# A change to a kernel

A Trainium2 kernel in Tile for eight cores. Each change is traced through the code before it is run; then its result is given, and at the end why.

## The inputs

From the reference program:

~~~python
kernel_name = 'mk_seq_preln_d1_jaxref_r4_5abbea'
~~~

The reference program's inputs, by name, type and shape, before any split over the cores:

~~~text
L0_attn_x: bfloat16 [4, 2048, 256]
L0_attn_Wq_down: bfloat16 [256, 1024]
L0_attn_Wk_down: bfloat16 [256, 1024]
L0_attn_Wv_down: bfloat16 [256, 1024]
L0_attn_Wq_up_c: bfloat16 [64, 8]
L0_attn_Wq_up_e: bfloat16 [64, 8]
L0_attn_Wk_up_c: bfloat16 [64, 8]
L0_attn_Wk_up_e: bfloat16 [64, 8]
L0_attn_Wv_up: bfloat16 [64, 16]
L0_attn_Wc: bfloat16 [256, 256]
L0_ffn_Wr: bfloat16 [256, 8]
L0_ffn_br: bfloat16 [8]
L0_ffn_W1: bfloat16 [8, 256, 512]
L0_ffn_b1: bfloat16 [8, 512]
L0_ffn_W2: bfloat16 [8, 512, 256]
L0_ffn_b2: bfloat16 [8, 256]
~~~

## The kernel

This version passes the check below.

~~~python
import ml_dtypes
import numpy as np
import concourse.bass as bass
import concourse.tile as tile
from concourse import mybir
from concourse.libnrt import PhysicalAddress, get_dma_mask_from_physical, logical_to_physical_core_id
from concourse.kernels.custom_comms.operand import DstId, remote_transfer
F32 = mybir.dt.float32
FR = mybir.dt.float32r
BF = mybir.dt.bfloat16
U32 = mybir.dt.uint32
ALU = mybir.AluOpType
ACT = mybir.ActivationFunctionType
ET = mybir.EngineType
AX = mybir.AxisListType
T = 2048
C = 256
NCH = 4
PIECES = ((0, 512), (512, 512), (1024, 512), (1536, 256), (1792, 256))
NH = 8
E = 8
SCALE = 0.25
BUDGET = 1200
CAP = 1700
EPS = 1e-5
SHIFT = (25.0, 50.0, 50.0, 50.0)
def input_shard_spec():
    return {
        "L0_attn_x": (("core_a", "core_b"), None, None),
        "L0_attn_Wq_down": (None, "hbm"),
        "L0_attn_Wk_down": (None, "hbm"),
        "L0_attn_Wv_down": (None, "hbm"),
    }
def _consts():
    dim = 8
    inv = 1.0 / 10000.0 ** (np.arange(0, dim, 2, dtype=np.float64) / dim)
    fr = np.arange(T, dtype=np.float64)[:, None] * inv[None, :]
    emb = np.concatenate([fr, fr], -1)
    cos, sin = np.cos(emb).T, np.sin(emb).T
    tab = np.zeros((32, T), np.float32)
    tab[0:8] = 1.0
    tab[8:16] = cos
    tab[16:24:2] = -sin[0::2]
    tab[17:24:2] = sin[1::2]
    tab[24] = 1.0
    tab = np.tile(tab, (4, 1)).astype(np.float32)
    ident = np.eye(128, dtype=np.float32)
    summ = np.zeros((128, 128), np.float32)
    for h in range(4):
        o = 32 * h
        for d in range(8):
            summ[o + d, o + d] = 1
            for a in (8, 16):
                for b in (8, 16):
                    summ[o + a + d, o + b + d] = 1
        summ[o + 24, o + 24] = 1
    even = (np.arange(128) % 2 == 0).astype(np.float32)[:, None]
    iota = np.tile(np.arange(8, dtype=np.float32), (128, 1))
    add = np.zeros((128, 8), np.float32)
    for h in range(4):
        for j in range(NCH):
            add[32 * h + 24, j] = -SHIFT[j] / SCALE
        add[32 * h + 24, 4] = 1.0
    pk = np.concatenate([ident, summ, iota, add, even], 1)
    return tab, np.ascontiguousarray(pk), ident.astype(ml_dtypes.bfloat16)
def kernel(tc, ins, outs):
    nc = tc.nc
    K = Kernel(tc, ins, outs)
    K.emit()
class Ring:
    def __init__(self, pool, n, name):
        self.pool, self.n, self.name, self.k = pool, n, name, 0
    def tile(self, shape, dtype, name):
        self.k = (self.k + 1) % self.n
        return self.pool.tile(shape, dtype, name=f"{self.name}{self.k}")
class Kernel:
    def __init__(self, tc, ins, outs):
        self.tc, self.nc, self.ins, self.out = tc, tc.nc, ins, outs[0]
    def emit(self):
        tc = self.tc
        with (
            tc.sbuf_pool(name="const", bufs=1) as self.cp,
            tc.sbuf_pool(name="work", bufs=2) as self.wp,
            tc.sbuf_pool(name="ppool", bufs=4) as self.ptp,
            tc.sbuf_pool(name="hpool", bufs=3) as self.hp,
            tc.psum_pool(name="sps", bufs=1) as sps,
            tc.psum_pool(name="pvps", bufs=1) as self.pvps,
            tc.psum_pool(name="misc", bufs=1) as mps,
        ):
            cp = self.cp
            self.sps = Ring(sps, 5, "sps")
            self.mps = Ring(mps, 2, "mps")
            self.yr = [cp.tile([128, 2, n // 2], BF, name=f"yr{i}") for i, (_, n) in enumerate(PIECES)]
            self.gat = [cp.tile([128, 8, n], BF, name=f"gat{i}") for i, (_, n) in enumerate(PIECES)]
            shared = [t[:] for t in self.yr + self.gat]
            with tc.collective(replica_groups=[list(range(8))], shared_outs=shared, sems=2 * len(PIECES)) as self.cc:
                with tc.manual_schedule(engines={ET.PE, ET.Activation, ET.DVE}):
                    self.body()
    def loads(self):
        nc, cp, ins = self.nc, self.cp, self.ins
        tab, pk, idb = _consts()
        tabd = nc.inline_tensor(tab)
        pkd = nc.inline_tensor(pk)
        idd = nc.inline_tensor(idb)
        x = ins["L0_attn_x"]
        self.xt = [cp.tile([128, 4, C], BF, name=f"xt{c}") for c in range(NCH)]
        self.pk = cp.tile([128, 273], F32, name="pk")
        self.idb = cp.tile([128, 128], BF, name="idb")
        self.tab, self.wd, self.up = {}, {}, {}
        def ldx(c):
            nc.sync.dma_start(self.xt[c][:], x[0, c * 512:(c + 1) * 512, :].rearrange("(t p) c -> p t c", p=128))
        def ldt(c):
            self.tab[c] = self.wp.tile([128, 512], F32, name="tab")
            nc.sync.dma_start(self.tab[c][:], tabd[:, c * 512:(c + 1) * 512])
        self.ldt = ldt
        def ldw(n, eng):
            t = self.wd[n] = cp.tile([128, 2, 512], BF, name=f"wd{n}")
            eng.dma_start(t[:], ins[f"L0_attn_W{n}_down"].rearrange("(a p) l -> p a l", p=128))
            t = self.up[n] = cp.tile([128, 16], BF, name=f"up{n}")
            parts = ((0, 8, f"L0_attn_W{n}_up_c"), (8, 16, f"L0_attn_W{n}_up_e")) if n != "v" else ((0, 16, "L0_attn_Wv_up"),)
            for lo, hi, name in parts:
                for half in range(2):
                    eng.dma_start(t[64 * half:64 * half + 64, lo:hi], ins[name][:, :])
        nc.scalar.dma_start(self.idb[:], idd[:, :])
        ldx(0)
        ldw("k", nc.scalar)
        ldw("q", nc.sync)
        nc.gpsimd.dma_start(self.pk[:], pkd[:, :])
        ldt(0)
        ldw("v", nc.sync)
        for c in range(1, 4):
            ldx(c)
        self.wc = cp.tile([128, 2, C], BF, name="wc")
        nc.sync.dma_start(self.wc[:], ins["L0_attn_Wc"].rearrange("(a p) c -> p a c", p=128))
        self.wr = cp.tile([128, 2, E], BF, name="wr")
        nc.sync.dma_start(self.wr[:], ins["L0_ffn_Wr"].rearrange("(a p) e -> p a e", p=128))
        self.br_b = cp.tile([128, E], BF, name="br_b")
        nc.sync.dma_start(self.br_b[:], ins["L0_ffn_br"][:].partition_broadcast(128))
        self.b1r = cp.tile([32, 128], BF, name="b1r")
        nc.sync.dma_start(self.b1r[:], ins["L0_ffn_b1"].rearrange("e (b f) -> (e b) f", f=128))
        self.b2 = cp.tile([E, C], BF, name="b2")
        nc.sync.dma_start(self.b2[:], ins["L0_ffn_b2"][:, :])
        self.w1 = [cp.tile([128, 2, 512], BF, name=f"w1_{e}") for e in range(E)]
        self.w2 = [cp.tile([128, 4, C], BF, name=f"w2_{e}") for e in range(E)]
        for e in range(E):
            nc.sync.dma_start(self.w1[e][:], ins["L0_ffn_W1"][e].rearrange("(a p) f -> p a f", p=128))
            nc.sync.dma_start(self.w2[e][:], ins["L0_ffn_W2"][e].rearrange("(b p) c -> p b c", p=128))
        par = nc.sync.partition_id() % 2
        self.xres = []
        for i, (q0, n) in enumerate(PIECES):
            t = cp.tile([128, n // 256, C], BF, name=f"xres{i}")
            v = x[0, q0:q0 + n, :].rearrange("(h t p) c -> p h t c", h=2, p=128)
            nc.sync.dma_start(t[:].unsqueeze(1), v[:, bass.ds(par, 1), :, :])
            self.xres.append(t)
    def warm(self, n):
        if not hasattr(self, "wz"):
            self.wz = self.cp.tile([128, 512], BF, name="wz")
            self.nc.gpsimd.memset(self.wz[:], 0.0)
        for _ in range(n):
            ps = self.mps.tile([128, 512], F32, name="mps")
            self.nc.tensor.matmul(ps[:], self.wz[:, 0:128], self.wz[:], start=True, stop=True)
    def setup(self):
        nc, cp = self.nc, self.cp
        pk = self.pk
        self.v = cp.tile([128, 16, NH, 32], BF, name="v")
        self.iota = pk[:, 256:264]
        self.addv = pk[:, 264:272]
        self.upx = {n: cp.tile([128, 64 if n != "v" else 32], BF, name=f"upx{n}") for n in "kqv"}
        for n in "kqv":
            nc.gpsimd.memset(self.upx[n][:], 0.0)
        self.mhalf = cp.tile([128, 4], F32, name="mhalf")
        nc.gpsimd.memset(self.mhalf[:], -0.5)
        self.base = cp.tile([128, 2], F32, name="base")
        nc.gpsimd.memset(self.base[:], float(np.exp(np.float64(1.0))))
        self.idr = cp.tile([128, 128], FR, name="idr")
        self.summ = cp.tile([128, 128], FR, name="summ")
        self.we = {}
        self.b1t = cp.tile([128, 32], F32, name="b1t")
    def upx_fill(self, n):
        nc, t, u = self.nc, self.upx[n], self.up[n]
        for half in range(2):
            r = slice(64 * half, 64 * half + 64)
            if n == "v":
                nc.vector.tensor_copy(t[r, 16 * half:16 * half + 16], u[r, :])
            else:
                o = 32 * half
                nc.vector.tensor_copy(t[r, o:o + 16], u[r, 0:16])
                nc.vector.tensor_copy(t[r, o + 16:o + 24:2], u[r, 9:16:2])
                nc.vector.tensor_copy(t[r, o + 17:o + 24:2], u[r, 8:16:2])
    def fold_a(self, n):
        nc = self.nc
        wt = self.hp.tile([128, 2, 4, 128], BF, name="h")
        ps = self.sps.tile([128, 2, 4, 128], BF, name="sps")
        for a in range(2):
            for hp in range(4):
                nc.tensor.transpose(ps[:, a, hp, :], self.wd[n][:, a, hp * 128:hp * 128 + 128], self.idb[:])
        nc.scalar.copy(wt[:], ps[:])
        return wt
    def fold_b(self, n, wt):
        nc = self.nc
        w = 64 if n != "v" else 32
        we = self.we[n] = self.cp.tile([128, 2, 4 * w], FR, name=f"we{n}")
        ps2 = self.sps.tile([128, 2, 4, w], F32, name="sps")
        for a in range(2):
            for hp in range(4):
                nc.tensor.matmul(ps2[:, a, hp, :], wt[:, a, hp, :], self.upx[n][:], start=True, stop=True)
        nc.scalar.copy(we[:], ps2[:].rearrange("p a h w -> p a (h w)"))
    def setup_b1(self):
        nc, cp = self.nc, self.cp
        ps = self.mps.tile([128, 32], BF, name="mps")
        nc.tensor.transpose(ps[:], self.b1r[:], self.idb[0:32, 0:32])
        nc.vector.tensor_copy(self.b1t[:], ps[:])
        self.nb1 = cp.tile([128, 32], F32, name="nb1")
        nc.vector.tensor_scalar(self.nb1[:], ps[:], -1.0, None, op0=ALU.mult)
        self.b2m = cp.tile([E, C], FR, name="b2m")
        self.b2e = cp.tile([E, C], FR, name="b2e")
        bm = cp.tile([128, E, 4, E], BF, name="bm")
        nc.gpsimd.memset(bm[:], 0.0)
        for e in range(E):
            nc.gpsimd.tensor_copy(bm[:, e, :, e], self.b1t[:, 4 * e:4 * e + 4])
        yield -4000
        ps = self.mps.tile([E, C], F32, name="mps")
        for e in range(E):
            for f in range(4):
                nc.tensor.matmul(ps[:], bm[:, e, f, :], self.w2[e][:, f, :], start=(e == 0 and f == 0), stop=(e == E - 1 and f == 3))
        nc.vector.tensor_tensor(self.b2e[:], ps[:], self.b2[:], op=ALU.add)
        nc.vector.scalar_tensor_tensor(self.b2m[:], ps[:], self.pk[0:E, 272:273], self.b2[:], op0=ALU.mult, op1=ALU.add)
        yield 4200
    def prep_x1(self, c):
        nc, wp = self.nc, self.wp
        xt = self.xt[c]
        st = wp.tile([128, 4, 6], F32, name="st")
        mv = wp.tile([128, 4, 2], F32, name="mv")
        for t in range(4):
            nc.vector.bn_stats(st[:, t, :], xt[:, t, :])
        for t in range(4):
            nc.vector.bn_aggr(mv[:, t, :], st[:, t, :])
        rs = wp.tile([128, 4], F32, name="rs")
        ve = wp.tile([128, 4], F32, name="ve")
        nc.vector.tensor_scalar(ve[:], mv[:, :, 1], EPS, None, op0=ALU.add)
        nc.gpsimd.tensor_tensor(rs[:], ve[:], self.mhalf[:], op=ALU.pow)
        return mv, rs
    def prep_x2(self, c, mv, rs):
        nc = self.nc
        xn = self.cp.tile([128, 4, C], FR, name="xn")
        for t in range(4):
            nc.vector.tensor_scalar(xn[:, t, :], self.xt[c][:, t, :], mv[:, t, 0:1], rs[:, t:t + 1], op0=ALU.subtract, op1=ALU.mult)
        return xn
    def prep_x3(self, c, xn):
        nc = self.nc
        xT = self.wp.tile([128, 2, 512], FR, name="xT")
        self.xT[c] = xT
        for a in range(2):
            ps = self.mps.tile([128, 512], F32, name="mps")
            for t in range(4):
                nc.tensor.matmul(ps[:, t * 128:t * 128 + 128], xn[:, t, a * 128:a * 128 + 128], self.idr[:], start=True, stop=True)
            if c == 0 and a == 0:
                nc.scalar.copy(xT[:, a, :], ps[:])
            else:
                nc.vector.tensor_copy(xT[:, a, :], ps[:])
            yield 520
    def prep_v(self, c):
        nc = self.nc
        ps = self.mps.tile([128, 4, 128], F32, name="mps")
        for t in range(4):
            for a in range(2):
                nc.tensor.matmul(ps[:, t, :], self.xT[c][:, a, t * 128:t * 128 + 128], self.we["v"][:, a, :], start=(a == 0), stop=(a == 1))
        nc.vector.tensor_copy(self.v[:, c * 4:c * 4 + 4, :, 0:16], ps[:].rearrange("p t (h d) -> p t h d", d=16))
        yield 1000
    def prep_qk(self, c, g):
        nc = self.nc
        self.q[c, g] = self.cp.tile([128, 512], FR, name=f"q{c}_{g}")
        self.k[c, g] = self.cp.tile([128, 512], FR, name=f"k{c}_{g}")
        kp = self.wp.tile([128, 512], FR, name="kp")
        for n, dst, col in (("k", kp, 4), ("q", self.q[c, g], c)):
            ps = self.mps.tile([128, 512], F32, name="mps")
            for a in range(2):
                nc.tensor.matmul(ps[:], self.we[n][:, a, g * 128:g * 128 + 128], self.xT[c][:, a, :], start=(a == 0), stop=(a == 1))
            nc.vector.scalar_tensor_tensor(dst[:], ps[:], self.addv[:, col:col + 1], self.tab[c][:], op0=ALU.add, op1=ALU.mult)
            yield 520
        ps = self.mps.tile([128, 512], F32, name="mps")
        nc.tensor.matmul(ps[:], self.summ[:], kp[:], start=True, stop=True)
        if c == 0 and g == 0:
            nc.scalar.copy(self.k[c, g][:], ps[:])
        else:
            nc.vector.tensor_copy(self.k[c, g][:], ps[:])
        yield 260
    def prep(self, c):
        self.ldt(c)
        mv, rs = self.prep_x1(c)
        yield -3500
        xn = self.prep_x2(c, mv, rs)
        yield -1200
        yield from self.prep_x3(c, xn)
        yield from self.prep_qk(c, 0)
        yield from self.prep_v(c)
        yield from self.prep_qk(c, 1)
    def scores(self, st):
        nc = self.nc
        g, q0, n = st["g"], st["q0"], st["n"]
        q, qo = self.q[q0 // 512, g], q0 % 512
        p = st["p"] = self.ptp.tile([128, 4, 512], BF, name="p")
        tot = sum(w for _, _, w, _ in st["segs"])
        pss = [self.sps.tile([128, 512], F32, name="sps") for _ in range(4)]
        for kb, off, w, col in st["segs"]:
            kc = (kb % 4) * 128
            for h in range(4):
                r = slice(32 * h, 32 * h + 32)
                nc.tensor.matmul(pss[h][:, col:col + w], self.k[kb // 4, g][r, kc:kc + 128], q[r, qo + off:qo + n], start=True, stop=True)
        for h in range(4):
            nc.scalar.activation(p[:, h, 0:tot], pss[h][:, 0:tot], ACT.Exp, scale=SCALE)
            if h % 2 == 1:
                for kb, off, w, col in st["segs"]:
                    if kb * 128 >= q0:
                        v = p[:, h - 1:h + 1, col:col + 128]
                        nc.gpsimd.affine_select(v, v, pattern=[[0, 2], [1, 128]], compare_op=ALU.is_ge, fill=0.0, base=0, channel_multiplier=-1)
    def pvmm(self, st):
        nc = self.nc
        g, n = st["g"], st["n"]
        if st["first"]:
            self.pv = self.pvps.tile([128, 512], F32, name="pv")
        for z, (kb, off, w, col) in enumerate(st["segs"]):
            for h in range(4):
                nc.tensor.matmul(self.pv[32 * h:32 * h + 32, off:n], self.v[:, kb, 4 * g + h, :], st["p"][:, h, col:col + w],
                                 start=st["first"] and z == 0, stop=st["last"] and z == len(st["segs"]) - 1, skip_group_check=True)
    def attn_pv_out(self, i, g):
        n = PIECES[i][1]
        pvs = self.wp.tile([128, 512], FR, name="kp")
        self.nc.vector.tensor_copy(pvs[:, 0:n], self.pv[:, 0:n])
        if g == 0:
            self.y[i] = self.wp.tile([128, 4, 2, 4, 16], BF, name="y")
        return pvs
    def attn_norm(self, i, g, pvs):
        nc = self.nc
        nq = PIECES[i][1] // 128
        ps = self.mps.tile([128, 4, 4, 32], F32, name="mps")
        for qt in range(nq):
            nc.tensor.matmul(ps[:, qt].rearrange("p h d -> p (h d)"), pvs[:, qt * 128:qt * 128 + 128], self.idr[:], start=True, stop=True)
        r = self.rr[:, i, g, 0:nq]
        nc.vector.reciprocal(r, ps[:, 0:nq, :, 16])
        nc.vector.tensor_tensor(self.y[i][:, 0:nq, g, :, :], ps[:, 0:nq, :, 0:16], r.unsqueeze(3).broadcast_to([128, nq, 4, 16]), op=ALU.mult)
        yield 520
    def attn_out(self, i):
        tc, nc = self.tc, self.nc
        n = PIECES[i][1]
        y = self.y[i]
        ps = self.mps.tile([128, 512], BF, name="mps")
        for qt in range(n // 128):
            nc.tensor.transpose(ps[:, qt * 128:qt * 128 + 128], y[:, qt].rearrange("p g h d -> p (g h d)"), self.idb[:])
        yT = self.cp.tile([128, 2, n // 2], BF, name=f"yT{i}")
        nc.vector.tensor_copy(yT[:], ps[:, 0:n].rearrange("p (a b) -> p a b", a=2))
        cc, dst = self.cc, self.yr[i]
        sem = cc.sems[i]
        for arm in tc.SwitchCoreId([ET.Pool], n=128):
            first = arm.logical - arm.logical % 8
            r = arm.logical % 8
            me = arm.pa.phys
            peer = logical_to_physical_core_id(first + (r ^ 1), arm.node_id_4, trn_type="TRN2")
            tr = []
            for to, half, eng in ((me, r % 2, 0x00FF), (peer, 1 - r % 2, 0xFF00)):
                pa = PhysicalAddress.from_phys(to)
                tr.append(remote_transfer(
                    dst_ids=[DstId(rid=pa.rid, pnc=pa.pnc)],
                    dma_engine_mask=get_dma_mask_from_physical(me, to) & eng,
                    remote_sem=sem.sem, src=yT[:, half, :], dst=dst[:, r % 2, :]))
            cc.remote_dma_fused(tr)
        cc.wait_inc(sem, 16, acquire=[dst[:]])
    def post(self, i):
        nc, wp, hp = self.nc, self.wp, self.hp
        q0, nq = PIECES[i]
        tail = i == len(PIECES) - 1
        T2 = nq // 256
        n = nq // 2
        yr = self.yr[i]
        x2 = wp.tile([128, 2, C], F32, name="x2")
        st = wp.tile([128, 2, 6], F32, name="st2")
        mv = wp.tile([128, 2, 2], F32, name="mv2")
        ps = self.mps.tile([128, 2, C], F32, name="mps")
        for t in range(T2):
            for s in range(2):
                nc.tensor.matmul(ps[:, t, :], yr[:, s, t * 128:t * 128 + 128], self.wc[:, s, :], start=(s == 0), stop=(s == 1))
        nc.vector.tensor_tensor(x2[:, 0:T2], ps[:, 0:T2], self.xres[i][:], op=ALU.add)
        for t in range(T2):
            nc.vector.bn_stats(st[:, t, :], x2[:, t, :])
        for t in range(T2):
            nc.vector.bn_aggr(mv[:, t, :], st[:, t, :])
        rs = wp.tile([128, 2], F32, name="rs2")
        ve = wp.tile([128, 2], F32, name="ve2")
        nc.vector.tensor_scalar(ve[:, 0:T2], mv[:, 0:T2, 1], EPS, None, op0=ALU.add)
        nc.gpsimd.tensor_tensor(rs[:, 0:T2], ve[:, 0:T2], self.mhalf[:, 0:T2], op=ALU.pow)
        if tail:
            self.warm(7)
        yield -3000
        xn = wp.tile([128, 2, C], BF, name="xn2")
        for t in range(T2):
            nc.vector.tensor_scalar(xn[:, t, :], x2[:, t, :], mv[:, t, 0:1], rs[:, t:t + 1], op0=ALU.subtract, op1=ALU.mult)
        yield -1000
        ps = self.mps.tile([128, 2, 256], BF, name="mps")
        for a in range(2):
            for t in range(T2):
                nc.tensor.transpose(ps[:, a, t * 128:t * 128 + 128], xn[:, t, a * 128:a * 128 + 128], self.idb[:])
        xT = wp.tile([128, 2, 256], BF, name="xT2")
        nc.vector.tensor_copy(xT[:, :, 0:n], ps[:, :, 0:n])
        yield -1000
        self.push(f"moe{i}", self.moe(i, x2, xT))
    def moe(self, i, x2, xT):
        nc, wp, hp = self.nc, self.wp, self.hp
        q0, nq = PIECES[i]
        tail = i == len(PIECES) - 1
        T2 = nq // 256
        n = nq // 2
        gt = wp.tile([128, 2, E], F32, name="gt")
        gb = wp.tile([128, 2, E], BF, name="gb")
        def router():
            ps = self.mps.tile([128, 2, E], F32, name="mps")
            for t in range(T2):
                for a in range(2):
                    nc.tensor.matmul(ps[:, t, :], xT[:, a, t * 128:t * 128 + 128], self.wr[:, a, :], start=(a == 0), stop=(a == 1))
            lg = wp.tile([128, 2, E], F32, name="lg")
            nc.vector.tensor_tensor(lg[:, 0:T2], ps[:, 0:T2], self.br_b[:].unsqueeze(1).broadcast_to([128, T2, E]), op=ALU.add)
            mx = wp.tile([128, 2, 8], F32, name="mx")
            ix = wp.tile([128, 2, 8], U32, name="ix")
            for t in range(T2):
                nc.vector.max_with_indices(mx[:, t, :], ix[:, t, :], lg[:, t, :])
            fx = wp.tile([128, 2, 2], F32, name="fx")
            nc.vector.tensor_copy(fx[:, 0:T2], ix[:, 0:T2, 0:2])
            d = wp.tile([128, 2], F32, name="d")
            nc.vector.tensor_tensor(d[:, 0:T2], mx[:, 0:T2, 1], mx[:, 0:T2, 0], op=ALU.subtract)
            ee = wp.tile([128, 2], F32, name="ee")
            nc.gpsimd.tensor_tensor(ee[:, 0:T2], self.base[:, 0:T2], d[:, 0:T2], op=ALU.pow)
            yield 0
            wv = wp.tile([128, 2, 2], F32, name="wv")
            nc.vector.tensor_scalar(d[:, 0:T2], ee[:, 0:T2], 1.0, None, op0=ALU.add)
            nc.vector.reciprocal(wv[:, 0:T2, 0], d[:, 0:T2])
            nc.vector.tensor_tensor(wv[:, 0:T2, 1], wv[:, 0:T2, 0], ee[:, 0:T2], op=ALU.mult)
            g1 = wp.tile([128, 2, E], F32, name="g1")
            for t in range(T2):
                nc.vector.tensor_scalar(g1[:, t, :], self.iota, fx[:, t, 0:1], wv[:, t, 0:1], op0=ALU.is_equal, op1=ALU.mult)
                nc.vector.tensor_scalar(gt[:, t, :], self.iota, fx[:, t, 1:2], wv[:, t, 1:2], op0=ALU.is_equal, op1=ALU.mult)
            nc.vector.tensor_tensor(gt[:, 0:T2], gt[:, 0:T2], g1[:, 0:T2], op=ALU.add)
            nc.vector.tensor_copy(gb[:, 0:T2], gt[:, 0:T2])
            yield 0
        acc = x2
        og = self.cp.tile([128, T2, C], BF, name=f"og{i}")
        def bias():
            ps = self.mps.tile([E, 2, 128], BF, name="mps")
            for t in range(T2):
                nc.tensor.transpose(ps[:, t, :], gb[:, t, :], self.idb[:])
            gT = wp.tile([E, 2, 128], FR, name="gT")
            nc.vector.tensor_copy(gT[:, 0:T2], ps[:, 0:T2])
            yield 130
            ps = self.mps.tile([128, 2, C], F32, name="mps")
            for t in range(T2):
                nc.tensor.matmul(ps[:, t, :], gT[:, t, :], (self.b2m if tail else self.b2e)[:], start=True, stop=True)
            nc.vector.tensor_tensor(acc[:, 0:T2], ps[:, 0:T2], x2[:, 0:T2], op=ALU.add)
            yield 260
        F = 512 // n
        def up(e):
            h = hp.tile([128, 4, 256], BF, name="h")
            for f0 in range(0, 4, F):
                ps = self.mps.tile([128, F, n], F32, name="mps")
                for u in range(F):
                    f = f0 + u
                    for a in range(2):
                        nc.tensor.matmul(ps[:, u, :], self.w1[e][:, a, f * 128:f * 128 + 128], xT[:, a, 0:n], start=(a == 0), stop=(a == 1))
                if tail and e % 2 == 1:
                    for u in range(F):
                        f = f0 + u
                        nc.scalar.activation(h[:, f, 0:n], ps[:, u, :], ACT.Relu, bias=self.b1t[:, e * 4 + f:e * 4 + f + 1])
                else:
                    b = self.nb1[:, e * 4 + f0:e * 4 + f0 + F].unsqueeze(2).broadcast_to([128, F, n])
                    nc.vector.tensor_tensor(h[:, f0:f0 + F, 0:n], ps[:], b, op=ALU.max)
                yield 520
            hs[e] = h
        def down(e):
            h = hs.pop(e)
            dst = og if e == E - 1 else acc
            for t in range(T2):
                ps = self.mps.tile([128, C], F32, name="mps")
                for f in range(4):
                    nc.tensor.matmul(ps[:], h[:, f, t * 128:t * 128 + 128], self.w2[e][:, f, :], start=(f == 0), stop=(f == 3))
                nc.vector.scalar_tensor_tensor(dst[:, t, :], ps[:], gt[:, t, e:e + 1], acc[:, t, :], op0=ALU.mult, op1=ALU.add)
                yield 520
        hs = {}
        rt = router()
        yield from up(0)
        next(rt)
        yield from up(1)
        next(rt)
        yield from up(2)
        yield from bias()
        yield from down(0)
        for e in range(1, E):
            if 2 < e + 1 < E:
                yield from up(e + 1)
            yield from down(e)
        cc, gat = self.cc, self.gat[i]
        sem = cc.sems[len(PIECES) + i]
        inc = cc.remote_dma_broadcast_einops(gat[:], og[:].rearrange("p t c -> p (t c)"), remote_sem=sem, repeat="R p f -> S p R f")
        cc.wait_inc(sem, inc, acquire=[gat[:]])
        for b in range(4):
            nc.sync.dma_start(self.out[b, q0:q0 + nq, :].rearrange("(r p) c -> p r c", p=128),
                              gat[:, 2 * b:2 * b + 2, :].rearrange("p r (t c) -> p (r t) c", c=C))
        yield 0
    def pull(self, floor, most):
        while self.credit > floor and most > 0:
            for b in self.bg:
                if b["ready"] <= self.now:
                    break
            else:
                return
            try:
                c = next(b["gen"])
                if c < 0:
                    b["ready"] = self.now - c
                else:
                    self.credit -= c
                    most -= c
                    self.now += c
            except StopIteration:
                self.bg.remove(b)
    def drain(self, name):
        for b in list(self.bg):
            if b["name"] == name:
                for _ in b["gen"]:
                    pass
                self.bg.remove(b)
    def push(self, name, gen, front=False, ready=-1):
        b = dict(name=name, gen=gen, ready=ready)
        self.bg.insert(0, b) if front else self.bg.append(b)
    def finish_piece(self, i, pvs):
        yield from self.attn_norm(i, 1, pvs)
        yield -900
        self.attn_out(i)
        yield -3800
        yield from self.post(i)
    def steps(self):
        out = []
        for i, (q0, n) in enumerate(PIECES):
            for g in range(2):
                kbs = list(range((q0 + n) // 128))
                per = 512 // n
                groups = [kbs[z:z + per] for z in range(0, len(kbs), per)]
                for z, ks in enumerate(groups):
                    segs, col = [], 0
                    for kb in ks:
                        off = max(kb * 128 - q0, 0)
                        segs.append((kb, off, n - off, col))
                        col += n - off
                    out.append(dict(i=i, g=g, q0=q0, n=n, segs=segs, tot=col, first=z == 0, last=z == len(groups) - 1))
        return out
    def body(self):
        nc, cp = self.nc, self.cp
        self.xT, self.q, self.k, self.y = {}, {}, {}, {}
        self.rr = cp.tile([128, len(PIECES), 2, 4, 4], F32, name="rr")
        self.loads()
        self.warm(8)
        self.setup()
        wk = self.fold_a("k")
        mv, rs = self.prep_x1(0)
        wq = self.fold_a("q")
        self.upx_fill("k")
        self.upx_fill("q")
        nc.vector.tensor_copy(self.idr[:], self.pk[:, 0:128])
        self.fold_b("k", wk)
        self.fold_b("q", wq)
        xn = self.prep_x2(0, mv, rs)
        nc.vector.tensor_copy(self.summ[:], self.pk[:, 128:256])
        self.upx_fill("v")
        nc.gpsimd.memset(self.v[:, :, :, 16:32], 1.0)
        for _ in self.prep_x3(0, xn):
            pass
        for _ in self.prep_qk(0, 0):
            pass
        wv = self.fold_a("v")
        self.fold_b("v", wv)
        self.credit = 0
        self.now = 0
        self.bg = []
        def rest0():
            yield from self.prep_v(0)
            yield from self.prep_qk(0, 1)
        self.push("p0", rest0())
        steps = self.steps()
        LAG = 2
        for s in range(len(steps) + LAG):
            frac = 1.0
            if s < len(steps):
                st = steps[s]
                if st["first"] and st["g"] == 0:
                    c = st["q0"] // 512
                    self.drain(f"prep{c}")
                    if st["q0"] % 512 == 0 and c < 3:
                        self.push(f"prep{c + 1}", self.prep(c + 1), front=c > 0)
                    if st["i"] == 0:
                        self.push("b1", self.setup_b1())
                if st["first"] and st["g"] == 1 and st["i"] == 0:
                    self.drain("p0")
                self.scores(st)
                t0 = self.now
                self.now += 110 + 260 * st["tot"] / 512
                frac = st["tot"] / 512
            self.credit = min(self.credit + BUDGET * (0.5 + 0.5 * frac), CAP)
            if s == 0:
                self.credit = 1100
            self.pull(800, 300)
            if s >= LAG:
                o = steps[s - LAG]
                self.now += 110 + 260 * o["tot"] / 512
                self.pvmm(o)
                if o["last"]:
                    pvs = self.attn_pv_out(o["i"], o["g"])
                    if o["g"] == 0:
                        self.push(f"norm{o['i']}", self.attn_norm(o["i"], 0, pvs), front=True, ready=self.now + 900)
                    else:
                        self.drain(f"norm{o['i']}")
                        self.drain(f"post{o['i'] - 1}")
                        self.drain(f"moe{o['i'] - 2}")
                        self.push(f"post{o['i']}", self.finish_piece(o["i"], pvs), front=True, ready=self.now + 900)
            self.pull(0, 900)
            self.now = max(self.now + 110, t0 + 4 * (0.84 * steps[min(s, len(steps) - 1)]["tot"] + 50))
        while self.bg:
            self.credit = 1e9
            self.pull(0, 1e9)
            self.now += 100
~~~

## The check

Each version is built for the chip and then run in the instruction-level simulator with its race detector on. The run must end, and the outputs must be finite and agree with the reference within bounds. A version can fail by a data race, a semaphore race, a deadlock, NaN or inf, wrong values, a read of memory that it has not written, or a refusal by the build. The simulator fills memory that was never written with NaN and refuses most reads of bytes that still belong to an earlier tile. Tile gives a tile its slot at its first write; tiles of one tag take their slots in the order in which the code first writes them, while other ready work may be reordered; a deadlock over slots is found when the kernel is built.

## Change 1, to the kernel above

~~~diff
--- before.py
+++ after.py
@@ -116,20 +116,27 @@
         def ldw(n, eng):
             t = self.wd[n] = cp.tile([128, 2, 512], BF, name=f"wd{n}")
             eng.dma_start(t[:], ins[f"L0_attn_W{n}_down"].rearrange("(a p) l -> p a l", p=128))
+        def ldu(n):
             t = self.up[n] = cp.tile([128, 16], BF, name=f"up{n}")
             parts = ((0, 8, f"L0_attn_W{n}_up_c"), (8, 16, f"L0_attn_W{n}_up_e")) if n != "v" else ((0, 16, "L0_attn_Wv_up"),)
             for lo, hi, name in parts:
                 for half in range(2):
-                    eng.dma_start(t[64 * half:64 * half + 64, lo:hi], ins[name][:, :])
+                    nc.gpsimd.dma_start(t[64 * half:64 * half + 64, lo:hi], ins[name][:, :])
+        ldw("k", nc.scalar)
+        ldx(0)
         nc.scalar.dma_start(self.idb[:], idd[:, :])
-        ldx(0)
-        ldw("k", nc.scalar)
         ldw("q", nc.sync)
-        nc.gpsimd.dma_start(self.pk[:], pkd[:, :])
+        nc.sync.dma_start(self.pk[:], pkd[:, :])
         ldt(0)
         ldw("v", nc.sync)
+        self.warm(0)
+        self.mhalf = cp.tile([128, 4], F32, name="mhalf")
+        nc.gpsimd.memset(self.mhalf[:], -0.5)
+        ldu("k")
+        ldu("q")
         for c in range(1, 4):
             ldx(c)
+        self.ldu = ldu
         self.wc = cp.tile([128, 2, C], BF, name="wc")
         nc.sync.dma_start(self.wc[:], ins["L0_attn_Wc"].rearrange("(a p) c -> p a c", p=128))
         self.wr = cp.tile([128, 2, E], BF, name="wr")
@@ -155,10 +162,10 @@
     def warm(self, n):
         if not hasattr(self, "wz"):
             self.wz = self.cp.tile([128, 512], BF, name="wz")
-            self.nc.gpsimd.memset(self.wz[:], 0.0)
+            self.nc.vector.memset(self.wz[:], 0.0)
+            self.wps = self.pvps.tile([128, 512], F32, name="pv")
         for _ in range(n):
-            ps = self.mps.tile([128, 512], F32, name="mps")
-            self.nc.tensor.matmul(ps[:], self.wz[:, 0:128], self.wz[:], start=True, stop=True)
+            self.nc.tensor.matmul(self.wps[:], self.wz[:, 0:128], self.wz[:], start=True, stop=True)
     def setup(self):
         nc, cp = self.nc, self.cp
         pk = self.pk
@@ -167,9 +174,7 @@
         self.addv = pk[:, 264:272]
         self.upx = {n: cp.tile([128, 64 if n != "v" else 32], BF, name=f"upx{n}") for n in "kqv"}
         for n in "kqv":
-            nc.gpsimd.memset(self.upx[n][:], 0.0)
-        self.mhalf = cp.tile([128, 4], F32, name="mhalf")
-        nc.gpsimd.memset(self.mhalf[:], -0.5)
+            nc.vector.memset(self.upx[n][:], 0.0)
         self.base = cp.tile([128, 2], F32, name="base")
         nc.gpsimd.memset(self.base[:], float(np.exp(np.float64(1.0))))
         self.idr = cp.tile([128, 128], FR, name="idr")
@@ -214,18 +219,24 @@
         nc.vector.tensor_scalar(self.nb1[:], ps[:], -1.0, None, op0=ALU.mult)
         self.b2m = cp.tile([E, C], FR, name="b2m")
         self.b2e = cp.tile([E, C], FR, name="b2e")
-        bm = cp.tile([128, E, 4, E], BF, name="bm")
-        nc.gpsimd.memset(bm[:], 0.0)
+        b1b = cp.tile([128, 32], BF, name="b1b")
+        nc.vector.tensor_copy(b1b[:], self.b1t[:])
+        yield -1500
+        ps = self.mps.tile([128, 2, E], F32, name="mps")
         for e in range(E):
-            nc.gpsimd.tensor_copy(bm[:, e, :, e], self.b1t[:, 4 * e:4 * e + 4])
-        yield -4000
+            for a in range(2):
+                for f in range(4):
+                    nc.tensor.matmul(ps[:, a, e:e + 1], self.w2[e][:, f, a * 128:a * 128 + 128], b1b[:, 4 * e + f:4 * e + f + 1], start=(f == 0), stop=(f == 3))
+        wb = cp.tile([128, 2, E], FR, name="wb")
+        nc.vector.tensor_copy(wb[:], ps[:])
+        yield 1800
+        yield -500
         ps = self.mps.tile([E, C], F32, name="mps")
-        for e in range(E):
-            for f in range(4):
-                nc.tensor.matmul(ps[:], bm[:, e, f, :], self.w2[e][:, f, :], start=(e == 0 and f == 0), stop=(e == E - 1 and f == 3))
+        for a in range(2):
+            nc.tensor.matmul(ps[:, a * 128:a * 128 + 128], wb[:, a, :], self.idr[:], start=True, stop=True)
         nc.vector.tensor_tensor(self.b2e[:], ps[:], self.b2[:], op=ALU.add)
         nc.vector.scalar_tensor_tensor(self.b2m[:], ps[:], self.pk[0:E, 272:273], self.b2[:], op0=ALU.mult, op1=ALU.add)
-        yield 4200
+        yield 260
     def prep_x1(self, c):
         nc, wp = self.nc, self.wp
         xt = self.xt[c]
@@ -554,32 +565,40 @@
         self.xT, self.q, self.k, self.y = {}, {}, {}, {}
         self.rr = cp.tile([128, len(PIECES), 2, 4, 4], F32, name="rr")
         self.loads()
+        self.setup()
         self.warm(8)
-        self.setup()
+        mv, rs = self.prep_x1(0)
         wk = self.fold_a("k")
-        mv, rs = self.prep_x1(0)
         wq = self.fold_a("q")
         self.upx_fill("k")
+        nc.vector.tensor_copy(self.idr[:], self.pk[:, 0:128])
         self.upx_fill("q")
-        nc.vector.tensor_copy(self.idr[:], self.pk[:, 0:128])
+        self.warm(2)
         self.fold_b("k", wk)
+        self.warm(2)
         self.fold_b("q", wq)
         xn = self.prep_x2(0, mv, rs)
         nc.vector.tensor_copy(self.summ[:], self.pk[:, 128:256])
-        self.upx_fill("v")
+        self.ldu("v")
         nc.gpsimd.memset(self.v[:, :, :, 16:32], 1.0)
         for _ in self.prep_x3(0, xn):
             pass
+        self.warm(3)
+        self.upx_fill("v")
         for _ in self.prep_qk(0, 0):
-            pass
-        wv = self.fold_a("v")
-        self.fold_b("v", wv)
+            self.warm(2)
+        self.warm(2)
         self.credit = 0
         self.now = 0
         self.bg = []
         def rest0():
+            wv = self.fold_a("v")
+            yield 500
+            yield -1000
+            self.fold_b("v", wv)
+            yield 300
+            yield from self.prep_qk(0, 1)
             yield from self.prep_v(0)
-            yield from self.prep_qk(0, 1)
         self.push("p0", rest0())
         steps = self.steps()
         LAG = 2
@@ -592,8 +611,8 @@
                     self.drain(f"prep{c}")
                     if st["q0"] % 512 == 0 and c < 3:
                         self.push(f"prep{c + 1}", self.prep(c + 1), front=c > 0)
-                    if st["i"] == 0:
-                        self.push("b1", self.setup_b1())
+                    if st["i"] == 1:
+                        self.push("b1", self.setup_b1(), front=True)
                 if st["first"] and st["g"] == 1 and st["i"] == 0:
                     self.drain("p0")
                 self.scores(st)
@@ -602,8 +621,10 @@
                 frac = st["tot"] / 512
             self.credit = min(self.credit + BUDGET * (0.5 + 0.5 * frac), CAP)
             if s == 0:
-                self.credit = 1100
+                self.credit = 1700
             self.pull(800, 300)
+            if s == LAG:
+                self.drain("p0")
             if s >= LAG:
                 o = steps[s - LAG]
                 self.now += 110 + 260 * o["tot"] / 512
~~~

### Trace

1. Inventory, in diff order.
- `loads`: up-weights split into `ldu`, on gpsimd; DMA order changed; `pk` moves to sync; `warm(0)` is called; `mhalf` is made here.
- `warm`: `wz` memset moves to DVE. One PSUM tile `self.wps` is taken from `pvps` under name `pv`; the loop writes it instead of a fresh `mps` ring tile.
- `setup`: `upx` memsets move to DVE; `mhalf` is removed.
- `setup_b1`: `bm` is replaced by `b1b`, `wb` and two short PSUM groups in `mps`.
- `body`: reordered; extra `warm` calls; `fold_a`/`fold_b` for v move into `rest0`, which runs `prep_qk` before `prep_v`.
- `steps` loop: b1 is pushed at piece 1, in front; credit is 1700; `drain("p0")` is added at `s == LAG`.

2. New names and first reads. `mhalf` is memset in `loads`, before `prep_x1(0)` reads it in `pow`. `ldu("k")` and `ldu("q")` precede `upx_fill("k")` and `upx_fill("q")`; `self.ldu = ldu` precedes `self.ldu("v")`, and `upx_fill("v")` follows that. `warm(0)` creates `wz` and `wps` without a matmul, and `hasattr` keeps later calls from remaking them. `setup` writes `upx` by memset before the fills. `idr` is copied before `prep_x3(0)`. Each has its writer first.

3. Does v exist before PV needs it? `rest0` makes `we["v"]` and then runs `prep_v(0)`. `pvmm` first runs at s=2. `if s == LAG: self.drain("p0")` stands ahead of it, and `drain` ignores `ready`, so `v[:, 0:4, :, 0:16]` is issued first. The other half is `memset(self.v[:, :, :, 16:32], 1.0)`. `prep_qk(0, 1)` is finished too, before g=1 scores at s=4. `xT[0]` is still live: tag `xT` has two slots, and only `xT[1]` can come in before s=2. This closes at the drain line.

4. `setup_b1` operands. `w2[e][:, f, a*128:...]` is [128,128] bf16, and `b1b[:, 4e+f : 4e+f+1]` is [128,1] bf16. The output is column e of `ps[:, a, :]`, in a [128,2,8] fp32 tile. Groups of four run one after another, each with `start=(f == 0)`. The Trainium skill's PSUM page says a first matmul clears the bits of the whole bank on its quadrants but not the data. A finished column is never accumulated again, so clearing is harmless. `wb` FR [128,2,8] against `idr` FR [128,128] gives [8,128] into column halves 0:128 and 128:256 of [8,256]. The sum is sum over ff of b1*w2 for each expert and column, the same quantity as the `bm` form.

5. Is `b2e` bound before `bias()` reads it? Piece 0 has one step per k-block, 4 per g, 8 in all. b1 is pushed at s=8. Piece 0's last PV is at s=9, which pushes `post0`; `moe0` is appended only when `post0` ends, behind sleeps of 900, 900, 3800, 3000, 1000 and 1000. b1 sleeps 1500 and 500 and stays ahead of `moe0` in the list. `up(0..2)` adds six yields of 520 before `bias`. The order holds in the scheduler's arithmetic.

6. `sps` and `h` slots in `rest0`. `fold_a("v")` takes the next `sps` slot, and its only reader, `nc.scalar.copy(wt[:], ps[:])`, is issued in the same segment. `wt` occupies one of three `h` slots, and `fold_b` reads it before any `moe` takes `h`. No cycle appears here.

7. Bank count: `sps` 5 + `pv` 1 + `mps` 2 = 8 banks, as before, because `wps` shares the tag `pv`. That sharing raises a question: when does `wps` give up the single slot of `pvps` (`bufs=1`)?
- First write of `wps`: `self.warm(8)` after `setup()`.
- Body uses: warm(2), warm(2), warm(3), `warm(2)` per `prep_qk` trip, then warm(2). All precede the step loop.
- First competitor: at s=2, `st["first"]` runs `self.pv = self.pvps.tile([128, 512], F32, name="pv")`, and its first matmul (kb 0, h 0) asks for the slot.

Were those the only uses, `wps` would be released after the last body warm matmul and `pv` would follow on PE in order.

8. Are there further callers of `warm`? `post` holds `if tail: self.warm(7)`, with `tail = i == len(PIECES) - 1`, so i=4. No hunk touches `post`, and the line remains. Formerly it took a new `mps` tile per matmul. Now `self.nc.tensor.matmul(self.wps[:], ...)` writes the very tile object created in `loads`. `wps` is never reassigned when `pvmm` makes new `pv` tiles.

9. Follow the slot. A tile's release depends on all its accessors, so `wps` is released only after the seven matmuls of `post(4)`. The tile `pv` for (i=0, g=0) needs the only `pv` slot at its first write and must wait for that release. PE is inside `tc.manual_schedule(engines={ET.PE, ET.Activation, ET.DVE})`, so PE keeps the written order: piece 0's `pvmm` matmuls stand before `post(4)`'s warm matmuls. The data closes the loop as well: `post(4)` is pushed only by `finish_piece(4)`, after the ten `pv` tiles; its wc matmuls read `yr[4]`, which comes from `attn_out(4)` and the last `pv`.

The cycle is: first `pv` write waits for `wps` release; release waits for tail `warm(7)`; tail `warm(7)` stands on PE after the first `pv` write. No free second slot exists. Every schedule that keeps PE order meets it.

10. Could the slot be taken away from `wps` early? That would make the tail matmuls write bytes owned by another tile, but release by all accessors does not allow it. The written order places the seven late accesses plainly in the trace of `wps`.

11. Weighing. Steps 2 to 6 show no fault in the new b1 arithmetic, the moved loads or the drains. The certain fault is the one `pv` slot held by `wps` until piece 4's tail warm-up, while piece 0's `pv` needs it first. The forecast is a slot deadlock, expected when the kernel is built, before any value is computed.

Verdict before the run: it deadlocks (chance of passing: 4 in 100).

### Result

The version deadlocked.

~~~text
concourse.bass_interp.DeadlockException: Deadlock detected!
Tile tab_1397 (needed by I-1398, InstDMACopy from kernel.py::114) is waiting for a slot of tag 'tab' (without tag= or offset=, a tile's tag is its name) of pool 'work' (bufs=2); all of that tag's slots are held by tab_394, tab_668.
Tile pv_475 (needed by I-476, InstMatmult from kernel.py::335) is waiting for a slot of tag 'pv' (without tag= or offset=, a tile's tag is its name) of pool 'pvps' (bufs=1); all of that tag's slots are held by pv_153.
If the tiles on a line above must be live at the same time, raise bufs= for their tag or give some of them another tag.
Core 0, ins I-477, InstMatmult from kernel.py::335 deadlocked waiting for instruction I-476, InstMatmult from kernel.py::335 to start in instruction I-477
Core 0, ins I-478, InstMatmult from kernel.py::335 deadlocked waiting for instruction I-476, InstMatmult from kernel.py::335 to start in instruction I-478
Core 0, ins I-485, InstMatmult from kernel.py::320 deadlocked waiting for instruction I-479, InstMatmult from kernel.py::335 to start in instruction I-485
Core 0, ins I-486, InstMatmult from kernel.py::320 deadlocked waiting for instruction I-485, InstMatmult from kernel.py::320 to start in instruction I-486
Core 0, ins I-487, InstMatmult from kernel.py::320 deadlocked waiting for instruction I-486, InstMatmult from kernel.py::320 to start in instruction I-487
Core 0, ins I-488, InstMatmult from kernel.py::320 deadlocked waiting for instruction I-487, InstMatmult from kernels/tile_own_4
~~~

## Trying a fix

Step 9 found this cycle: pv_153 is `self.wps`, and pv_475, piece 0's first `pv`, is needed by I-476. The tab line, tab_1397 behind tab_394 and tab_668, likely only follows from the stalled PE. Warm-up tiles must end before later `pv` tiles; the message is cut.

~~~diff
--- before.py
+++ after.py
@@ -164,7 +164,7 @@
             self.wz = self.cp.tile([128, 512], BF, name="wz")
             self.nc.vector.memset(self.wz[:], 0.0)
-            self.wps = self.pvps.tile([128, 512], F32, name="pv")
         for _ in range(n):
-            self.nc.tensor.matmul(self.wps[:], self.wz[:, 0:128], self.wz[:], start=True, stop=True)
+            ps = self.pvps.tile([128, 512], F32, name="pv")
+            self.nc.tensor.matmul(ps[:], self.wz[:, 0:128], self.wz[:], start=True, stop=True)
     def setup(self):
         nc, cp = self.nc, self.cp
~~~

Each warm-up matmul now owns a short `pv` tile, released before the next. All body warm-ups precede the first `pvmm`, and the seven of `post(4)` follow the tenth `pv` tile and its copy in `attn_pv_out`, so one slot suffices and the banks stay 8. The remaining risk is a fault hidden in the reordered loads, `rest0` or the new b1 arithmetic; the orders recounted there hold, so a pass is likely. Chance of passing: 88 in 100.

The patched version passed the check.

The pass confirms that with `self.wps` gone the `pv` slot wait is cured for the check, and that the `tab` wait went with it; the patched version was not run on a chip. It does not prove each moved line of the change alone. What is given up is the one `wps` tile kept for all warm-ups. Another place to mend is `post(4)`, whose `self.warm(7)` could write an `mps` tile of its own.

## Why change 1 failed

Tile's rule decides the case: a tile is released only after all its accessors, and another tile of its tag in a pool with `bufs=1` waits for that at its first write. `manual_schedule` keeps the written order on PE, so no reordering can bring the late accesses forward. Before the change each warm matmul took its own tile from the `mps` ring, so no warm tile outlived its call.

On a chip. The build stops while the instructions are being ordered, so no program exists and nothing reaches a chip.

The trace in hindsight. Step 8 and the PE-order argument of step 9 decided it and hold: the late caller in `post(4)` and the order on PE. Step 7 rightly found the shared tag.

Step 9 is false in "The data closes the loop as well": the seven warm matmuls read only `wz` and write only `wps`, so no data ties them to `yr[4]` or to the last `pv`. The wc matmuls do read `yr[4]`, but only the written order on PE puts the warm matmuls behind them.

Step 1 is false in "two short PSUM groups in `mps`": the new `setup_b1` opens 16 groups of four matmuls (8 values of e, 2 of a) and two single-matmul groups, 18 in two `mps` tiles. Step 4's operands and sums hold regardless.

The recounts in steps 3, 5 and 7 stand: eight steps for piece 0, six `up` yields, eight banks. The patched version keeps the same `setup_b1`, `rest0` and drains, and its pass agrees with steps 2 to 6 that they hide no further fault.

To carry over. When a scratch tile is made once and kept on the object under a tag shared with a `bufs=1` accumulator, list every caller of the helper to the end of the kernel: its slot is not free until the last one, so any other tile of that tag first written after the scratch tile's first write and before that caller, on an engine kept in written order, closes a cycle.
